# A change to a kernel

A Trainium2 kernel in raw Bass. Each change is traced through the code before it is run; then its result is given, and at the end why.

## The inputs

From the reference program:

~~~python
kernel_name = 'mk_rec_standalone_d1_rec_r8_c638b6'
~~~

The reference program's inputs, by name, type and shape:

~~~text
r_idx: int32 [2048, 26]
L0_rec_fm_emb: float32 [26, 12500, 16]
L0_rec_dnn_emb: float32 [26, 12500, 16]
L0_rec_lin_w: float32 [26, 12500]
L0_rec_fm_bias: float32 []
L0_rec_W1: float32 [416, 64]
L0_rec_b1: float32 [64]
L0_rec_W2: float32 [64, 32]
L0_rec_b2: float32 [32]
L0_rec_W3: float32 [32, 1]
L0_rec_b3: float32 [1]
L0_rec_Wf: float32 [2, 1]
L0_rec_bf: float32 [1]
~~~

## The kernel

This version passes the check below.

~~~python
from contextlib import ExitStack
import concourse.bass as bass
from concourse import mybir
P = 128
F32 = mybir.dt.float32
I32 = mybir.dt.int32
U32 = mybir.dt.uint32
ALU = mybir.AluOpType
ACT = mybir.ActivationFunctionType
AX = mybir.AxisListType
def deepfm_kernel(nc, r_idx, rows_dram, fm_bias, W1, b1, W2, b2, W3, b3, Wf, bf, out, V, DIRECT):
    B, F = r_idx.shape
    ROW = rows_dram.shape[1]
    D1, D2 = W2.shape
    E = W1.shape[0] // F
    TILES = B // P
    DNN, FM, FM_LIN = slice(0, E), slice(E, 2 * E), slice(E, ROW)
    TERMS = E + 2
    assert ROW == 2 * E + 1
    S = F - DIRECT
    GROUP = 4
    GROUPS = TILES // GROUP
    TOP = 8
    HEAD = 3
    REACH = S - HEAD
    ROUND = 8
    ROUNDS = -(-GROUP * REACH // ROUND)
    OVER_TILE = 1
    STRIDE_BITS = (F * V).bit_length()
    STRIDE = 1 << STRIDE_BITS
    assert TILES % GROUP == 0 and GROUP * STRIDE <= 1 << 24
    PER = P // E
    CHUNKS = [(f, min(PER, S - f)) for f in range(0, S, PER)] + [(S, DIRECT)]
    FULL = S // PER
    REST = (S - FULL * PER) * E
    SLAB = 32
    assert len(CHUNKS) == FULL + 2 and DIRECT <= PER and S <= SLAB and GROUP * SLAB == P
    with ExitStack() as ctx:
        def sb(name, shape, dt=F32):
            return ctx.enter_context(nc.sbuf_tensor(name, shape, dt))
        def bank(name, dt=F32):
            return ctx.enter_context(nc.psum_tensor(name, [P, 512], dt))
        def sem(name):
            return ctx.enter_context(nc.semaphore(name))
        key_base = sb("key_base", [P, GROUP, F])
        tile_no = sb("tile_no", [P, GROUP])
        ident = sb("ident", [P, P])
        last_dnn = sb("last_dnn", [P, S, E])
        last_terms = sb("last_terms", [P, GROUP, TERMS])
        last_square_sink = sb("last_square_sink", [P, E])
        w1 = sb("w1", [P, len(CHUNKS), D1])
        w2 = sb("w2", [D1, D2])
        w3 = sb("w3", [D2, 1])
        b1c = sb("b1c", [D1, 1])
        b2c = sb("b2c", [D2, 1])
        scal = sb("scal", [P, 5])
        fm_bias_c, b3_c, bf_c, wf0_c, wf1_c = (scal[:, i:i + 1] for i in range(5))
        const_c = sb("const_c", [P, 2])
        idx = sb("idx", [P, TILES, F], I32)
        capped = sb("capped", [P, TILES, F])
        wrap = sb("wrap", [P, TILES, F])
        value = sb("value", [P, TILES, F])
        based = sb("based", [P, TILES, F])
        key = sb("key", [P, TILES, F])
        direct_rows = sb("direct_rows", [P, TILES + GROUP, DIRECT], U32)
        keys = sb("keys", [P, TILES + GROUP, S])
        at_last = sb("at_last", [P, TILES, SLAB])
        at_last_t = sb("at_last_t", [P, GROUPS, P])
        last_count = sb("last_count", [P, TILES])
        beyond = sb("beyond", [P, TILES])
        left = sb("left", [P, TILES])
        over_length = sb("over_length", [P, GROUPS])
        longest = sb("longest", [GROUPS, 1])
        longest_row = sb("longest_row", [1, GROUPS])
        longest_i = sb("longest_i", [1, GROUPS], I32)
        so_far = sb("so_far", [1, GROUPS])
        zeros_row = sb("zeros_row", [1, GROUPS])
        over_count = sb("over_count", [1, GROUPS + 1], I32)
        first_length = sb("first_length", [1, GROUPS])
        first_end = sb("first_end", [1, GROUPS])
        first_count = sb("first_count", [1, GROUPS], I32)
        tile_keys = sb("tile_keys", [P, GROUP, S])
        top = sb("top", [P, GROUP, TOP])
        entry_key = sb("entry_key", [P, GROUP, TOP])
        entry_row = sb("entry_row", [P, GROUP, HEAD], U32)
        direct_row = sb("direct_row", [P, GROUP, DIRECT], U32)
        packed = sb("packed", [P, GROUP, HEAD + DIRECT, ROW])
        dnn_in = sb("dnn_in", [P, GROUP, F, E])
        tile_squares = sb("tile_squares", [P, GROUP])
        square_sink = sb("square_sink", [P, HEAD + DIRECT, E])
        pool_keys = sb("pool_keys", [P, GROUP, S])
        pool_keys_next = sb("pool_keys_next", [P, GROUP, S])
        over_top = sb("over_top", [P, ROUND])
        over_key = sb("over_key", [P, ROUND])
        over_top_i = sb("over_top_i", [P, ROUND], U32)
        over_row = sb("over_row", [P, ROUND], U32)
        over_tile = sb("over_tile", [P, ROUND], U32)
        over_of = sb("over_of", [P, GROUP, ROUND])
        over_packed = sb("over_packed", [P, ROUND, ROW])
        over_split = sb("over_split", [P, GROUP, E + 1, ROUND])
        over_squares = sb("over_squares", [P, GROUP, E, ROUND])
        round_terms = sb("round_terms", [P, GROUP, TERMS])
        dnn_t = [sb(f"dnn_t{i}", [P, len(CHUNKS), P]) for i in range(2)]
        h1 = sb("h1", [D1, P])
        h2 = sb("h2", [D2, P])
        head_terms = sb("head_terms", [P, TILES, TERMS])
        all_over_terms = sb("all_over_terms", [P, TILES, TERMS])
        last_share = sb("last_share", [P, TILES, TERMS])
        fetched_terms = sb("fetched_terms", [P, TILES, TERMS])
        terms = sb("terms", [P, TILES, TERMS])
        fm_sum_sq = sb("fm_sum_sq", [P, TILES, E])
        sq_of_sum = sb("sq_of_sum", [P, TILES])
        pair_diff = sb("pair_diff", [P, TILES])
        fm_out = sb("fm_out", [P, TILES])
        fm_part = sb("fm_part", [P, TILES])
        logit = sb("logit", [P, TILES])
        y = sb("y", [P, TILES])
        match = bank("match", I32)[:, 0:GROUP * HEAD * S].rearrange("p (q j f) -> p q j f", j=HEAD, f=S)
        OVER_HALF = ROUND // 2
        over_match = [bank(f"over_match{i}", I32)[:, 0:OVER_HALF * GROUP * REACH]
                      .rearrange("p (j q f) -> p j q f", q=GROUP, f=REACH) for i in range(2)]
        dnn_tp = [bank(f"dnn_tp{i}")[:].rearrange("p (c b) -> p c b", b=P) for i in range(2)]
        mask_ps = bank("mask_ps")[:].rearrange("p (c b) -> p c b", b=P)
        hidden_ps = bank("hidden_ps")
        h1_ps, h2_ps = hidden_ps[0:D1, 0:P], hidden_ps[0:D2, P:2 * P]
        ends_ps = bank("ends_ps")
        len_ps, dnn_ps = ends_ps[:, 0:P], ends_ps[:, P:P + TILES]
        direct_tp = len_ps
        share_ps = ends_ps[:, P + TILES:P + TILES + TILES * TERMS].rearrange("p (t n) -> p t n", n=TERMS)
        waits_over = sem("waits_over")
        idx_loaded = sem("idx_loaded")
        last_loaded = sem("last_loaded")
        w1_loaded = sem("w1_loaded")
        small_loaded = sem("small_loaded")
        base_made = sem("base_made")
        ident_made = sem("ident_made")
        cleared = sem("cleared")
        key_step = sem("key_step")
        at_last_made = sem("at_last_made")
        lengths_made = sem("lengths_made")
        lengths_t = sem("lengths_t")
        longest_made = sem("longest_made")
        longest_t = sem("longest_t")
        over_known = sem("over_known")
        last_terms_made = sem("last_terms_made")
        mask_t = sem("mask_t")
        mask_t_kept = sem("mask_t_kept")
        share_made = sem("share_made")
        share_kept = sem("share_kept")
        const_step = sem("const_step")
        group_step = sem("group_step")
        list_made = sem("list_made")
        over_list_made = sem("over_list_made")
        extra_list_made = sem("extra_list_made")
        direct_made = sem("direct_made")
        head_landed = [sem(f"head_landed{q}") for q in range(GROUP)]
        direct_landed = [sem(f"direct_landed{q}") for q in range(GROUP)]
        direct_put = sem("direct_put")
        over_landed = sem("over_landed")
        over_step = sem("over_step")
        defaults_set = sem("defaults_set")
        tile_placed = sem("tile_placed")
        transposed = sem("transposed")
        direct_transposed = sem("direct_transposed")
        dnn_t_kept = sem("dnn_t_kept")
        h1_done = sem("h1_done")
        h1_kept = sem("h1_kept")
        h2_done = sem("h2_done")
        h2_kept = sem("h2_kept")
        dnn_done = sem("dnn_done")
        end_step = sem("end_step")
        logit_done = sem("logit_done")
        y_done = sem("y_done")
        stored = sem("stored")
        def wait_alone(eng, semaphore, count):
            eng.wait_ge(semaphore, count)
            eng.sem_inc(waits_over, 1)
        block = ctx.enter_context(nc.Block())
        @block.sync
        def _(sp):
            sp.dma_start(idx[:], r_idx.rearrange("(p t) f -> p t f", p=P)).then_inc(idx_loaded, 16)
            last = rows_dram[1:F * V + 1, :].rearrange("(f v) r -> f v r", v=V)[:, V - 1, :]
            sp.dma_start(last_dnn[:], last[0:S, DNN].unsqueeze(0).broadcast_to([P, S, E])).then_inc(last_loaded, 16)
            sp.wait_ge(cleared, 1)
            for q in range(GROUP):
                sp.dma_start(last_terms[q * SLAB:q * SLAB + S, q, 0:E + 1], last[0:S, FM_LIN]).then_inc(last_loaded, 16)
            sp.dma_start(w1[:, 0:FULL, :], W1[0:FULL * P, :].rearrange("(c k) n -> k c n", k=P)
                         ).then_inc(w1_loaded, 16)
            sp.dma_start(w1[0:REST, FULL, :], W1[FULL * P:S * E, :]).then_inc(w1_loaded, 16)
            sp.dma_start(w1[0:DIRECT * E, FULL + 1, :], W1[S * E:F * E, :]).then_inc(w1_loaded, 16)
            sp.wait_ge(y_done, 1)
            sp.dma_start(out.rearrange("(p t) -> p t", p=P), y[:]).then_inc(stored, 16)
            sp.wait_ge(stored, 16)
        @block.gpsimd
        def _(pool):
            for q in range(GROUP):
                nc.gpsimd.iota(key_base[:, q, 0:S], [[V, S]], base=1 + q * STRIDE, channel_multiplier=0,
                               allow_small_or_imprecise_dtypes=True).then_inc(base_made, 1)
            nc.gpsimd.iota(key_base[:, :, S:F], [[0, GROUP], [V, DIRECT]], base=1 + S * V, channel_multiplier=0,
                           allow_small_or_imprecise_dtypes=True).then_inc(base_made, 1)
            nc.gpsimd.iota(tile_no[:], [[1, GROUP]], base=0, channel_multiplier=0,
                           allow_small_or_imprecise_dtypes=True).then_inc(base_made, 1)
            nc.gpsimd.memset(ident[:], 0.0).then_inc(ident_made, 1)
            pool.wait_ge(ident_made, 1)
            nc.gpsimd.affine_select(out=ident[:], in_=ident[:], compare_op=ALU.not_equal, fill=1.0, base=0,
                                    pattern=[[-1, P]], channel_multiplier=1).then_inc(ident_made, 1)
            def fetch(rows, numbers, semaphore):
                nc.gpsimd.indirect_dma_start(out=rows, out_offset=None, in_=rows_dram,
                                             in_offset=bass.IndirectOffsetOnAxis(ap=numbers, axis=0)
                                             ).then_inc(semaphore, 16)
            def fetch_head(g, q):
                wait_alone(pool, list_made, GROUP * g + q + 1)
                for j in range(HEAD):
                    fetch(packed[:, q, j, :], entry_row[:, q, j:j + 1], head_landed[q])
            def fetch_direct(g, q):
                wait_alone(pool, direct_made, GROUP * g + q + 1)
                for i in range(DIRECT):
                    fetch(packed[:, q, HEAD + i, :], direct_row[:, q, i:i + 1], direct_landed[q])
            def fetch_round(j, n):
                with pool.If(n > j):
                    fetch(over_packed[:, j, :], over_row[:, j:j + 1], over_landed)
                    if j + 1 < ROUND:
                        fetch_round(j + 1, n)
            with pool.Fori(0, GROUPS) as g:
                for q in range(GROUP):
                    if q == OVER_TILE:
                        pool.wait_ge(over_known, 2)
                        n = pool.value_load(longest_i[0:1, bass.ds(g, 1)], min_val=0, max_val=GROUP * REACH)
                        wait_alone(pool, over_list_made, g + 1)
                        fetch_round(0, n)
                        with pool.If(n > ROUND):
                            with pool.Fori(1, ROUNDS) as r:
                                with pool.If(n > r * ROUND):
                                    pool.wait_ge(extra_list_made, 1)
                                    pool.sem_clear(extra_list_made)
                                    fetch_round(0, n - r * ROUND)
                    if q == 0:
                        fetch_direct(g, q)
                        fetch_head(g, q)
                    else:
                        fetch_head(g, q)
                        fetch_direct(g, q)
        @block.vector
        def _(dve):
            steps = [0]
            def made(ins):
                ins.then_inc(key_step, 1)
                steps[0] += 1
                dve.wait_ge(key_step, steps[0])
            def make_keys(t0, t1):
                ts, n = slice(t0, t1), (t1 - t0) // GROUP
                made(nc.vector.tensor_scalar(capped[:, ts], idx[:, ts], float(V - 1), float(-V), ALU.min, ALU.max))
                nc.vector.tensor_tensor(based[:, ts].rearrange("p (g q) f -> p g (q f)", q=GROUP),
                                        capped[:, ts].rearrange("p (g q) f -> p g (q f)", q=GROUP),
                                        key_base[:].rearrange("p q f -> p (q f)").unsqueeze(1)
                                        .broadcast_to([P, n, GROUP * F]), ALU.add)
                made(nc.vector.tensor_scalar(wrap[:, ts], capped[:, ts], 0.0, float(V), ALU.is_lt, ALU.mult))
                nc.vector.tensor_tensor(value[:, ts], capped[:, ts], wrap[:, ts], ALU.add)
                made(nc.vector.tensor_tensor(key[:, ts], based[:, ts], wrap[:, ts], ALU.add))
                if t0 == 0:
                    nc.vector.tensor_copy(direct_row[:], key[:, 0:GROUP, S:F]).then_inc(direct_made, GROUP)
                else:
                    nc.vector.tensor_copy(direct_rows[:, ts], key[:, ts, S:F]).then_inc(key_step, 1)
                    steps[0] += 1
                made(nc.vector.scalar_tensor_tensor(out=keys[:, ts], in0=value[:, ts, 0:S], scalar=float(V - 1),
                                                    in1=key[:, ts, 0:S], op0=ALU.is_lt, op1=ALU.mult))
            def take_keys(q, t):
                return nc.vector.tensor_copy(tile_keys[:, q:q + 1, :], keys[:, bass.ds(t, 1), :])
            def find_top(q):
                return nc.vector.max(top[:, q, :], tile_keys[:, q, :])
            def make_entry_row(q):
                return nc.vector.tensor_scalar(entry_row[:, q, :], top[:, q, 0:HEAD], float(-q * STRIDE), 0.0,
                                               ALU.add, ALU.max)
            def make_entry_key(q):
                return nc.vector.tensor_scalar(entry_key[:, q, 0:HEAD], top[:, q, 0:HEAD], 0.5, None, ALU.max)
            def leave(q):
                return nc.vector.match_replace(pool_keys[:, q, :], entry_key[:, q, :], tile_keys[:, q, :], 0.0)
            def match_head(q):
                return nc.vector.tensor_tensor(match[:, q], tile_keys[:, q, :].unsqueeze(1).broadcast_to([P, HEAD, S]),
                                               entry_key[:, q, 0:HEAD].unsqueeze(2).broadcast_to([P, HEAD, S]),
                                               ALU.is_equal)
            def find_over_top():
                return nc.vector.max(over_top[:], pool_keys[:, :, 0:REACH])
            def over_top_to_int():
                return nc.vector.tensor_copy(over_top_i[:], over_top[:])
            def make_over_row():
                return nc.vector.tensor_scalar(over_row[:], over_top_i[:], STRIDE - 1, None, ALU.bitwise_and)
            def make_over_key():
                return nc.vector.tensor_scalar(over_key[:], over_top[:], 0.5, None, ALU.max)
            def make_over_tile():
                return nc.vector.tensor_scalar(over_tile[:], over_top_i[:], STRIDE_BITS, None,
                                               ALU.logical_shift_right)
            def make_over_of():
                return nc.vector.tensor_tensor(over_of[:], over_tile[:].unsqueeze(1).broadcast_to([P, GROUP, ROUND]),
                                               tile_no[:].unsqueeze(2).broadcast_to([P, GROUP, ROUND]), ALU.is_equal)
            def make_list(q, t):
                made(take_keys(q, t))
                made(find_top(q))
                make_entry_row(q).then_inc(list_made, 1)
                made(make_entry_key(q))
                leave(q).then_inc(key_step, 1)
                match_head(q).then_inc(key_step, 1)
                steps[0] += 2
            def match_over(j):
                return nc.vector.tensor_tensor(over_match[j // OVER_HALF][:, j % OVER_HALF], pool_keys[:, :, 0:REACH],
                                               over_key[:, j:j + 1].unsqueeze(2).broadcast_to([P, GROUP, REACH]),
                                               ALU.is_equal)
            def did(ins):
                ins.then_inc(group_step, 1)
                steps[0] += 1
                return steps[0]
            def after(step):
                dve.wait_ge(group_step, step)
            def place(q, j):
                m = S - j
                return nc.vector.copy_predicated(
                    dnn_in[:, q, 0:m, :], match[:, q][:, j, 0:m].unsqueeze(2).broadcast_to([P, m, E]),
                    packed[:, q, j, DNN].unsqueeze(1).broadcast_to([P, m, E]))
            def sum_head(t, q):
                return nc.vector.tensor_reduce(head_terms[:, bass.ds(t, 1), 0:E + 1],
                                               packed[:, q:q + 1, :, FM_LIN].rearrange("p q j e -> p q e j"),
                                               AX.X, ALU.add)
            def sum_squares(q):
                return nc.vector.tensor_tensor_reduce(out=square_sink[:], in0=packed[:, q, :, FM],
                                                      in1=packed[:, q, :, FM], scale=1.0, scalar=0.0,
                                                      op0=ALU.mult, op1=ALU.add,
                                                      accum_out=tile_squares[:, q:q + 1])
            def renew(g, q, placed):
                wait_alone(dve, direct_put, GROUP * g + q + 1)
                if q >= OVER_TILE:
                    wait_alone(dve, tile_placed, GROUP * g + q + 1)
                after(placed)
                make_entry_row(q).then_inc(list_made, 1)
                nc.vector.tensor_copy(direct_row[:, q:q + 1, :], direct_rows[:, bass.ds(GROUP * (g + 1) + q, 1), :]
                                      ).then_inc(direct_made, 1)
                did(match_head(q))
            def tile_steps(g, q):
                t, complete = GROUP * g + q, q >= OVER_TILE
                used = steps[0]
                wait_alone(dve, defaults_set, t + 1)
                wait_alone(dve, head_landed[q], 16 * HEAD * (g + 1))
                placed = 0
                for j in range(HEAD):
                    if j:
                        after(placed)
                    if j == HEAD - 1 and complete:
                        place(q, j).then_inc(tile_placed, 1)
                    else:
                        placed = did(place(q, j))
                    if j == 0:
                        keys_taken = did(take_keys(q, t + GROUP))
                    elif j == 1:
                        after(keys_taken)
                        top_found = did(find_top(q))
                after(top_found)
                entry_keyed = did(make_entry_key(q))
                if q == OVER_TILE - 1:
                    did(match_over(0))
                if q == OVER_TILE:
                    for p in range(OVER_TILE):
                        did(leave(p))
                if q:
                    renew(g, q - 1, used)
                if complete:
                    after(entry_keyed)
                    pool_left = did(leave(q))
                if q == GROUP - 1:
                    after(pool_left)
                    over_found = did(find_over_top())
                    after(over_found)
                    over_int = did(over_top_to_int())
                    after(over_int)
                    make_over_row().then_inc(over_list_made, 1)
                    did(make_over_key())
                    over_tiled = did(make_over_tile())
                    after(over_tiled)
                    did(make_over_of())
                wait_alone(dve, direct_landed[q], 16 * DIRECT * (g + 1))
                squared = did(sum_squares(q))
                did(sum_head(t, q))
                if q == GROUP - 1:
                    after(squared)
                    did(nc.vector.tensor_copy(head_terms[:, bass.ds(GROUP * g, GROUP), E + 1], tile_squares[:]))
            def sum_round(t, m, step, adding, final):
                into = round_terms[:] if adding else all_over_terms[:, bass.ds(t, GROUP), :]
                split, squares = over_split[:, :, :, 0:m], over_squares[:, :, :, 0:m]
                dve.wait_ge(over_step, step)
                nc.vector.tensor_tensor(split, over_packed[:, 0:m, FM_LIN].rearrange("p j e -> p e j").unsqueeze(1)
                                        .broadcast_to([P, GROUP, E + 1, m]),
                                        over_of[:, :, 0:m].unsqueeze(2).broadcast_to([P, GROUP, E + 1, m]), ALU.mult
                                        ).then_inc(over_step, 1)
                dve.wait_ge(over_step, step + 1)
                nc.vector.tensor_tensor(squares, split[:, :, 0:E, :], split[:, :, 0:E, :], ALU.mult
                                        ).then_inc(over_step, 1)
                nc.vector.tensor_reduce(into[:, :, 0:E + 1], split, AX.X, ALU.add).then_inc(over_step, 1)
                dve.wait_ge(over_step, step + 3)
                last = nc.vector.tensor_reduce(into[:, :, E + 1], squares, AX.XY, ALU.add)
                if final:
                    last.then_inc(tile_placed, OVER_TILE)
                else:
                    last.then_inc(over_step, 1)
                    dve.wait_ge(over_step, step + 4)
            def place_over(j, step):
                nc.vector.copy_predicated(
                    dnn_in[:, :, 0:REACH, :],
                    over_match[j // OVER_HALF][:, j % OVER_HALF].unsqueeze(3).broadcast_to([P, GROUP, REACH, E]),
                    over_packed[:, j, DNN].unsqueeze(1).unsqueeze(1).broadcast_to([P, GROUP, REACH, E])
                ).then_inc(over_step, 1)
                if j + 1 == ROUND:
                    return step + 1
                match_over(j + 1).then_inc(over_step, 1)
                return step + 2
            def extra_rounds(g, n):
                before = dve.value_load(over_count[0:1, bass.ds(g, 1)], min_val=0, max_val=16 * TILES * REACH)
                mine = all_over_terms[:, bass.ds(GROUP * g, GROUP), :]
                with dve.Fori(1, ROUNDS) as r:
                    with dve.If(n > r * ROUND):
                        dve.sem_clear(over_step)
                        nc.vector.match_replace(pool_keys_next[:, :, 0:REACH], over_top[:],
                                                pool_keys[:, :, 0:REACH], 0.0).then_inc(over_step, 1)
                        dve.wait_ge(over_step, 1)
                        nc.vector.tensor_copy(pool_keys[:, :, 0:REACH], pool_keys_next[:, :, 0:REACH]
                                              ).then_inc(over_step, 1)
                        dve.wait_ge(over_step, 2)
                        find_over_top().then_inc(over_step, 1)
                        dve.wait_ge(over_step, 3)
                        over_top_to_int().then_inc(over_step, 1)
                        dve.wait_ge(over_step, 4)
                        make_over_row().then_inc(extra_list_made, 1)
                        make_over_key().then_inc(over_step, 1)
                        make_over_tile().then_inc(over_step, 1)
                        dve.wait_ge(over_step, 6)
                        make_over_of().then_inc(over_step, 1)
                        match_over(0).then_inc(over_step, 1)
                        with dve.If(n > r * ROUND + ROUND):
                            wait_alone(dve, over_landed, before + 16 * ROUND * (r + 1))
                        with dve.Else():
                            wait_alone(dve, over_landed, before + 16 * n)
                        dve.wait_ge(over_step, 8)
                        place_round(g, 1, n - r * ROUND, place_over(0, 8), adding=True)
                        dve.sem_clear(over_step)
                        nc.vector.tensor_tensor(mine, mine, round_terms[:], ALU.add).then_inc(over_step, 1)
                        dve.wait_ge(over_step, 1)
            def place_round(g, j, n, step, adding=False):
                if j == ROUND:
                    if adding:
                        sum_round(GROUP * g, j, step, adding, final=False)
                    else:
                        with dve.If(n > ROUND):
                            sum_round(GROUP * g, j, step, adding, final=False)
                            extra_rounds(g, n)
                            dve.sem_inc(tile_placed, OVER_TILE)
                        with dve.Else():
                            sum_round(GROUP * g, j, step, adding, final=True)
                    return
                with dve.If(n > j):
                    dve.wait_ge(over_step, step)
                    place_round(g, j + 1, n, place_over(j, step), adding)
                with dve.Else():
                    sum_round(GROUP * g, j, step, adding, final=not adding)
            def place_overflow(g, n, target):
                placed = steps[0]
                wait_alone(dve, defaults_set, GROUP * (g + 1))
                with dve.If(n > 0):
                    wait_alone(dve, over_landed, target)
                    after(placed)
                    place_round(g, 1, n, place_over(0, 0))
                with dve.Else():
                    after(placed)
                    nc.vector.memset(round_terms[:], 0.0).then_inc(over_step, 1)
                    dve.wait_ge(over_step, 1)
                    nc.vector.tensor_copy(all_over_terms[:, bass.ds(GROUP * g, GROUP), :], round_terms[:]
                                          ).then_inc(tile_placed, OVER_TILE)
            nc.vector.memset(last_terms[:], 0.0).then_inc(cleared, 1)
            nc.vector.memset(keys[:, TILES:TILES + GROUP, :], 0.0)
            nc.vector.memset(direct_rows[:, TILES:TILES + GROUP, :], 0)
            dve.wait_ge(base_made, GROUP + 2)
            dve.wait_ge(idx_loaded, 16)
            nc.vector.memset(entry_key[:], -1.0)
            make_keys(0, GROUP)
            make_list(0, 0)
            nc.vector.memset(at_last[:], 0.0).then_inc(cleared, 1)
            make_keys(GROUP, TILES)
            make_list(1, 1)
            dve.wait_ge(cleared, 2)
            nc.vector.tensor_scalar(at_last[:, :, 0:S], value[:, :, 0:S], float(V - 1), None, ALU.is_equal
                                    ).then_inc(at_last_made, 1)
            dve.wait_ge(at_last_made, 1)
            made(nc.vector.tensor_reduce(last_count[:], at_last[:], AX.X, ALU.add))
            made(nc.vector.tensor_scalar(beyond[:], last_count[:], -1.0, float(S - HEAD), ALU.mult, ALU.add))
            made(nc.vector.tensor_scalar(left[:], beyond[:], 0.0, None, ALU.max))
            nc.vector.tensor_reduce(over_length[:], left[:].rearrange("p (g q) -> p g q", q=GROUP), AX.X, ALU.add
                                    ).then_inc(lengths_made, 1)
            make_list(2, 2)
            make_list(3, 3)
            dve.wait_ge(key_step, steps[0])
            made(find_over_top())
            made(over_top_to_int())
            make_over_row().then_inc(over_list_made, 1)
            made(make_over_key())
            made(make_over_tile())
            made(make_over_of())
            dve.wait_ge(lengths_t, 1)
            nc.vector.tensor_reduce(longest[:], len_ps[0:GROUPS, :], AX.X, ALU.max).then_inc(longest_made, 1)
            nc.vector.memset(zeros_row[:], 0.0)
            nc.vector.memset(over_count[:], 0)
            dve.wait_ge(longest_t, 1)
            nc.vector.tensor_copy(longest_i[:], len_ps[0:1, 0:GROUPS]).then_inc(over_known, 1)
            made(nc.vector.tensor_copy(longest_row[:], len_ps[0:1, 0:GROUPS]))
            made(nc.vector.tensor_tensor_scan(so_far[:], longest_row[:], zeros_row[:], 0.0, ALU.add, ALU.add))
            made(nc.vector.tensor_scalar(over_count[:, 1:GROUPS + 1], so_far[:], 16.0, None, ALU.mult))
            made(nc.vector.tensor_scalar(first_length[:], longest_row[:], float(ROUND), 16.0, ALU.min, ALU.mult))
            made(nc.vector.tensor_tensor(first_end[:], first_length[:], over_count[:, 0:GROUPS], ALU.add))
            nc.vector.tensor_scalar(first_count[:], first_end[:], 1.0, None, ALU.max).then_inc(over_known, 1)
            dve.wait_ge(small_loaded, 16 * 8)
            nc.vector.tensor_scalar(const_c[:, 0:1], b3_c, wf1_c, bf_c, ALU.mult, ALU.add).then_inc(const_step, 1)
            dve.wait_ge(const_step, 1)
            nc.vector.tensor_scalar(const_c[:, 1:2], fm_bias_c, wf0_c, const_c[:, 0:1], ALU.mult, ALU.add
                                    ).then_inc(const_step, 1)
            dve.wait_ge(over_known, 2)
            with dve.Fori(0, GROUPS) as g:
                steps[0] = 0
                n = dve.value_load(longest_i[0:1, bass.ds(g, 1)], min_val=0, max_val=GROUP * REACH)
                target = dve.value_load(first_count[0:1, bass.ds(g, 1)], min_val=1, max_val=16 * TILES * REACH)
                for q in range(GROUP):
                    if q == OVER_TILE:
                        place_overflow(g, n, target)
                    tile_steps(g, q)
                renew(g, GROUP - 1, steps[0])
                after(steps[0])
                dve.sem_clear(over_step)
                dve.sem_clear(group_step)
            def ended(n, ins):
                ins.then_inc(end_step, 1)
                dve.wait_ge(end_step, n)
            dve.wait_ge(share_kept, 1)
            ended(1, nc.vector.tensor_tensor(fetched_terms[:], all_over_terms[:], last_share[:], ALU.add))
            ended(2, nc.vector.tensor_tensor(terms[:], fetched_terms[:], head_terms[:], ALU.add))
            ended(3, nc.vector.tensor_tensor(fm_sum_sq[:], terms[:, :, 0:E], terms[:, :, 0:E], ALU.mult))
            ended(4, nc.vector.tensor_reduce(sq_of_sum[:], fm_sum_sq[:], AX.X, ALU.add))
            ended(5, nc.vector.tensor_tensor(pair_diff[:], sq_of_sum[:], terms[:, :, E + 1], ALU.subtract))
            ended(6, nc.vector.scalar_tensor_tensor(out=fm_out[:], in0=pair_diff[:], scalar=0.5, in1=terms[:, :, E],
                                                    op0=ALU.mult, op1=ALU.add))
            dve.wait_ge(const_step, 2)
            ended(7, nc.vector.tensor_scalar(fm_part[:], fm_out[:], wf0_c, const_c[:, 1:2], ALU.mult, ALU.add))
            dve.wait_ge(dnn_done, TILES)
            nc.vector.scalar_tensor_tensor(out=logit[:], in0=dnn_ps, scalar=wf1_c, in1=fm_part[:],
                                           op0=ALU.mult, op1=ALU.add).then_inc(logit_done, 1)
        @block.tensor
        def _(pe):
            pe.wait_ge(ident_made, 2)
            pe.wait_ge(at_last_made, 1)
            for g in range(GROUPS):
                last = nc.tensor.transpose(mask_ps[:, g, :],
                                           at_last[:, g * GROUP:(g + 1) * GROUP, :].rearrange("p t f -> p (t f)"),
                                           ident[:])
            last.then_inc(mask_t, 1)
            pe.wait_ge(lengths_made, 1)
            nc.tensor.transpose(len_ps[0:GROUPS, :], over_length[:], ident[:]).then_inc(lengths_t, 1)
            pe.wait_ge(longest_made, 1)
            nc.tensor.transpose(len_ps[0:1, 0:GROUPS], longest[:], ident[0:GROUPS, 0:GROUPS]).then_inc(longest_t, 1)
            pe.wait_ge(over_known, 2)
            pe.wait_ge(last_terms_made, GROUP)
            pe.wait_ge(mask_t_kept, 1)
            for g in range(GROUPS):
                last = nc.tensor.matmul(share_ps[:, g * GROUP:(g + 1) * GROUP, :].rearrange("p t n -> p (t n)"),
                                        lhsT=at_last_t[:, g, :], rhs=last_terms[:].rearrange("p q n -> p (q n)"),
                                        start=True, stop=True)
            last.then_inc(share_made, 1)
            pe.wait_ge(share_kept, 1)
            pe.wait_ge(w1_loaded, 48)
            pe.wait_ge(small_loaded, 16 * 8)
            with pe.Fori(0, GROUPS) as g:
                for q in range(GROUP):
                    t, k = GROUP * g + q, q % 2
                    pe.wait_ge(tile_placed, t + 1)
                    for c, (f, n) in enumerate(CHUNKS[:-1]):
                        last = nc.tensor.transpose(dnn_tp[k][0:n * E, c, :],
                                                   dnn_in[:, q, f:f + n, :].rearrange("p f e -> p (f e)"), ident[:])
                    last.then_inc(transposed, 1)
                    wait_alone(pe, direct_put, t + 1)
                    nc.tensor.transpose(direct_tp[0:DIRECT * E, :],
                                        dnn_in[:, q, S:F, :].rearrange("p f e -> p (f e)"), ident[:]
                                        ).then_inc(direct_transposed, 1)
                    for c, (f, n) in enumerate(CHUNKS):
                        if c == 0:
                            wait_alone(pe, dnn_t_kept, 3 * t + 1)
                        elif c >= FULL:
                            wait_alone(pe, dnn_t_kept, 3 * t + 2 + c - FULL)
                        last = nc.tensor.matmul(h1_ps, lhsT=w1[0:n * E, c, :], rhs=dnn_t[k][0:n * E, c, :],
                                                start=c == 0, stop=c == len(CHUNKS) - 1)
                    last.then_inc(h1_done, 1)
                    wait_alone(pe, h1_kept, t + 1)
                    nc.tensor.matmul(h2_ps, lhsT=w2[:], rhs=h1[:], start=True, stop=True).then_inc(h2_done, 1)
                    pe.wait_ge(h2_kept, t + 1)
                    nc.tensor.matmul(dnn_ps[:, bass.ds(t, 1)], lhsT=h2[:], rhs=w3[:], start=True, stop=True
                                     ).then_inc(dnn_done, 1)
        @block.scalar
        def _(act):
            nc.scalar.preload_act_table(ACT.Sigmoid)
            act.dma_start(w2[:], W2).then_inc(small_loaded, 16)
            act.dma_start(w3[:], W3).then_inc(small_loaded, 16)
            act.dma_start(b1c[:], b1.unsqueeze(1)).then_inc(small_loaded, 16)
            act.dma_start(b2c[:], b2.unsqueeze(1)).then_inc(small_loaded, 16)
            act.dma_start(fm_bias_c, fm_bias.unsqueeze(0).broadcast_to([P, 1])).then_inc(small_loaded, 16)
            act.dma_start(b3_c, b3.unsqueeze(0).broadcast_to([P, 1])).then_inc(small_loaded, 16)
            act.dma_start(bf_c, bf.unsqueeze(0).broadcast_to([P, 1])).then_inc(small_loaded, 16)
            act.dma_start(scal[:, 3:5], Wf.rearrange("a b -> b a").broadcast_to([P, 2])).then_inc(small_loaded, 16)
            def set_defaults(q):
                nc.scalar.copy(dnn_in[:, q, 0:S, :], last_dnn[:]).then_inc(defaults_set, 1)
            act.wait_ge(last_loaded, 16 * (GROUP + 1))
            for q in range(GROUP):
                set_defaults(q)
            for q in range(GROUP):
                fields = slice(q * SLAB, q * SLAB + S)
                nc.scalar.activation(last_square_sink[fields, :], last_terms[fields, q, 0:E], ACT.Square,
                                     accum_out=last_terms[fields, q, E + 1:TERMS]).then_inc(last_terms_made, 1)
            act.wait_ge(mask_t, 1)
            nc.scalar.copy(at_last_t[:], mask_ps).then_inc(mask_t_kept, 1)
            act.wait_ge(share_made, 1)
            nc.scalar.copy(last_share[:], share_ps).then_inc(share_kept, 1)
            act.wait_ge(small_loaded, 16 * 8)
            with act.Fori(0, GROUPS) as g:
                for q in range(GROUP):
                    t, k = GROUP * g + q, q % 2
                    wait_alone(act, direct_landed[q], 16 * DIRECT * (g + 1))
                    nc.scalar.copy(dnn_in[:, q, S:F, :], packed[:, q, HEAD:HEAD + DIRECT, DNN]
                                   ).then_inc(direct_put, 1)
                    act.wait_ge(transposed, t + 1)
                    nc.scalar.copy(dnn_t[k][:, 0:FULL, :], dnn_tp[k][:, 0:FULL, :]).then_inc(dnn_t_kept, 1)
                    nc.scalar.copy(dnn_t[k][0:REST, FULL, :], dnn_tp[k][0:REST, FULL, :]).then_inc(dnn_t_kept, 1)
                    act.wait_ge(direct_transposed, t + 1)
                    nc.scalar.copy(dnn_t[k][0:DIRECT * E, FULL + 1, :], direct_tp[0:DIRECT * E, :]
                                   ).then_inc(dnn_t_kept, 1)
                    set_defaults(q)
                    act.wait_ge(h1_done, t + 1)
                    nc.scalar.activation(h1[:], h1_ps, ACT.Relu, bias=b1c[:, 0:1]).then_inc(h1_kept, 1)
                    act.wait_ge(h2_done, t + 1)
                    nc.scalar.activation(h2[:], h2_ps, ACT.Relu, bias=b2c[:, 0:1]).then_inc(h2_kept, 1)
            act.wait_ge(logit_done, 1)
            nc.scalar.activation(y[:], logit[:], ACT.Sigmoid).then_inc(y_done, 1)
DIRECT_FIELDS = (1, 20, 21, 22)
_NAMES = ["r_idx", "rows", "fm_bias", "W1", "b1", "W2", "b2", "W3", "b3", "Wf", "bf"]
def kernel(**inputs):
    import numpy as np
    import concourse.bacc as bacc
    from concourse.bass_utils import run_bass_kernel_spmd
    given = {n: np.asarray(inputs[n if n == "r_idx" else "L0_rec_" + n]) for n in _NAMES if n != "rows"}
    dnn_emb, fm_emb, lin_w = (np.asarray(inputs["L0_rec_" + n]) for n in ("dnn_emb", "fm_emb", "lin_w"))
    F, V, E = dnn_emb.shape
    order = [f for f in range(F) if f not in DIRECT_FIELDS] + list(DIRECT_FIELDS)
    dnn_emb, fm_emb, lin_w = dnn_emb[order], fm_emb[order], lin_w[order]
    given["r_idx"] = given["r_idx"][:, order]
    given["W1"] = given["W1"].reshape(F, E, -1)[order].reshape(F * E, -1)
    rows = np.zeros((1 + F * V, 2 * E + 1), dnn_emb.dtype)
    rows[1:] = np.concatenate([dnn_emb, fm_emb, lin_w[:, :, None]], axis=2).reshape(F * V, 2 * E + 1)
    given["rows"] = rows
    given["fm_bias"] = given["fm_bias"].reshape(1)
    nc = bacc.Bacc("TRN2", target_bir_lowering=False, num_devices=1)
    arrays, args = {}, []
    for name in _NAMES:
        a = np.ascontiguousarray(given[name])
        arrays[f"in_{name}"] = a
        args.append(nc.dram_tensor(f"in_{name}", a.shape, mybir.dt.from_np(a.dtype), kind="ExternalInput").ap())
    B = given["r_idx"].shape[0]
    args.append(nc.dram_tensor("out", (B,), F32, kind="ExternalOutput").ap())
    deepfm_kernel(nc, *args, V, len(DIRECT_FIELDS))
    r = run_bass_kernel_spmd(nc, [arrays], core_ids=[0])
    return r.results[0]["out"]
~~~

## The check

Each version is built for the chip and then run in the instruction-level simulator with its race detector on. The run must end, and the outputs must be finite and agree with the reference within bounds. A version can fail by a data race, a semaphore race, a deadlock, NaN or inf, wrong values, a read of memory that it has not written, or a refusal by the build. The simulator fills memory that was never written with NaN and refuses most reads of bytes that still belong to an earlier tile. The race detector takes semaphore waits and drains, with what follows from them, as order. Queue order serves between TensorE's matmuls and transposes, except in the row-tile case below; on another engine it does not order a compute instruction's write after an earlier compute instruction's read, whatever the distance. It also counts as data races, when nothing orders them, two engines on one PSUM bank and 32-partition quadrant, reads included; two matmuls from different row tiles of one tiling mode into one bank and quadrant; and two Pool instructions in which different Q7 cores both read or both write the same 16 partitions, the cores being counted from each operand's start partition. A wait on an engine's compute instruction covers its earlier compute instructions. Most reads of SBUF or PSUM bytes last written under another tensor's name are refused, padding included.

## Change 1, to the kernel above

~~~diff
--- before.py
+++ after.py
@@ -61,7 +61,6 @@
         wrap = sb("wrap", [P, TILES, F])
         value = sb("value", [P, TILES, F])
         based = sb("based", [P, TILES, F])
-        key = sb("key", [P, TILES, F])
         direct_rows = sb("direct_rows", [P, TILES + GROUP, DIRECT], U32)
         keys = sb("keys", [P, TILES + GROUP, S])
         at_last = sb("at_last", [P, TILES, SLAB])
@@ -121,8 +120,8 @@
                       .rearrange("p (j q f) -> p j q f", q=GROUP, f=REACH) for i in range(2)]
         dnn_tp = [bank(f"dnn_tp{i}")[:].rearrange("p (c b) -> p c b", b=P) for i in range(2)]
         mask_ps = bank("mask_ps")[:].rearrange("p (c b) -> p c b", b=P)
-        hidden_ps = bank("hidden_ps")
-        h1_ps, h2_ps = hidden_ps[0:D1, 0:P], hidden_ps[0:D2, P:2 * P]
+        h1_ps = bank("h1_ps")[0:D1, 0:P]
+        h2_ps = mask_ps[0:D2, 0, :]
         ends_ps = bank("ends_ps")
         len_ps, dnn_ps = ends_ps[:, 0:P], ends_ps[:, P:P + TILES]
         direct_tp = len_ps
@@ -224,7 +223,7 @@
             with pool.Fori(0, GROUPS) as g:
                 for q in range(GROUP):
                     if q == OVER_TILE:
-                        pool.wait_ge(over_known, 2)
+                        pool.wait_ge(over_known, 1)
                         n = pool.value_load(longest_i[0:1, bass.ds(g, 1)], min_val=0, max_val=GROUP * REACH)
                         wait_alone(pool, over_list_made, g + 1)
                         fetch_round(0, n)
@@ -247,23 +246,19 @@
                 ins.then_inc(key_step, 1)
                 steps[0] += 1
                 dve.wait_ge(key_step, steps[0])
-            def make_keys(t0, t1):
-                ts, n = slice(t0, t1), (t1 - t0) // GROUP
+            def make_values(ts):
                 made(nc.vector.tensor_scalar(capped[:, ts], idx[:, ts], float(V - 1), float(-V), ALU.min, ALU.max))
-                nc.vector.tensor_tensor(based[:, ts].rearrange("p (g q) f -> p g (q f)", q=GROUP),
-                                        capped[:, ts].rearrange("p (g q) f -> p g (q f)", q=GROUP),
-                                        key_base[:].rearrange("p q f -> p (q f)").unsqueeze(1)
-                                        .broadcast_to([P, n, GROUP * F]), ALU.add)
                 made(nc.vector.tensor_scalar(wrap[:, ts], capped[:, ts], 0.0, float(V), ALU.is_lt, ALU.mult))
-                nc.vector.tensor_tensor(value[:, ts], capped[:, ts], wrap[:, ts], ALU.add)
-                made(nc.vector.tensor_tensor(key[:, ts], based[:, ts], wrap[:, ts], ALU.add))
-                if t0 == 0:
-                    nc.vector.tensor_copy(direct_row[:], key[:, 0:GROUP, S:F]).then_inc(direct_made, GROUP)
-                else:
-                    nc.vector.tensor_copy(direct_rows[:, ts], key[:, ts, S:F]).then_inc(key_step, 1)
-                    steps[0] += 1
-                made(nc.vector.scalar_tensor_tensor(out=keys[:, ts], in0=value[:, ts, 0:S], scalar=float(V - 1),
-                                                    in1=key[:, ts, 0:S], op0=ALU.is_lt, op1=ALU.mult))
+                return nc.vector.tensor_tensor(value[:, ts], capped[:, ts], wrap[:, ts], ALU.add)
+            def make_based(ts, groups):
+                return nc.vector.tensor_tensor(
+                    based[:, ts].rearrange("p (g q) f -> p g (q f)", q=GROUP),
+                    value[:, ts].rearrange("p (g q) f -> p g (q f)", q=GROUP),
+                    key_base[:].rearrange("p q f -> p (q f)").unsqueeze(1).broadcast_to([P, groups, GROUP * F]),
+                    ALU.add)
+            def make_keys(ts):
+                return nc.vector.scalar_tensor_tensor(out=keys[:, ts], in0=value[:, ts, 0:S], scalar=float(V - 1),
+                                                      in1=based[:, ts, 0:S], op0=ALU.is_lt, op1=ALU.mult)
             def take_keys(q, t):
                 return nc.vector.tensor_copy(tile_keys[:, q:q + 1, :], keys[:, bass.ds(t, 1), :])
             def find_top(q):
@@ -293,14 +288,14 @@
             def make_over_of():
                 return nc.vector.tensor_tensor(over_of[:], over_tile[:].unsqueeze(1).broadcast_to([P, GROUP, ROUND]),
                                                tile_no[:].unsqueeze(2).broadcast_to([P, GROUP, ROUND]), ALU.is_equal)
-            def make_list(q, t):
-                made(take_keys(q, t))
-                made(find_top(q))
-                make_entry_row(q).then_inc(list_made, 1)
-                made(make_entry_key(q))
-                leave(q).then_inc(key_step, 1)
-                match_head(q).then_inc(key_step, 1)
-                steps[0] += 2
+            def make_lists(qs):
+                for step in (lambda q: take_keys(q, q)), find_top, make_entry_key:
+                    for q in qs:
+                        last = step(q)
+                        if q == qs[-1]:
+                            made(last)
+                for q in qs:
+                    make_entry_row(q).then_inc(list_made, 1)
             def match_over(j):
                 return nc.vector.tensor_tensor(over_match[j // OVER_HALF][:, j % OVER_HALF], pool_keys[:, :, 0:REACH],
                                                over_key[:, j:j + 1].unsqueeze(2).broadcast_to([P, GROUP, REACH]),
@@ -474,15 +469,17 @@
             nc.vector.memset(last_terms[:], 0.0).then_inc(cleared, 1)
             nc.vector.memset(keys[:, TILES:TILES + GROUP, :], 0.0)
             nc.vector.memset(direct_rows[:, TILES:TILES + GROUP, :], 0)
+            nc.vector.memset(at_last[:], 0.0)
+            made(nc.vector.memset(entry_key[:], -1.0))
             dve.wait_ge(base_made, GROUP + 2)
             dve.wait_ge(idx_loaded, 16)
-            nc.vector.memset(entry_key[:], -1.0)
-            make_keys(0, GROUP)
-            make_list(0, 0)
-            nc.vector.memset(at_last[:], 0.0).then_inc(cleared, 1)
-            make_keys(GROUP, TILES)
-            make_list(1, 1)
-            dve.wait_ge(cleared, 2)
+            first, rest = slice(0, GROUP), slice(GROUP, TILES)
+            made(make_values(first))
+            made(make_based(first, 1))
+            nc.vector.tensor_copy(direct_row[:], based[:, first, S:F]).then_inc(direct_made, GROUP)
+            made(make_keys(first))
+            make_lists([0])
+            made(make_values(rest))
             nc.vector.tensor_scalar(at_last[:, :, 0:S], value[:, :, 0:S], float(V - 1), None, ALU.is_equal
                                     ).then_inc(at_last_made, 1)
             dve.wait_ge(at_last_made, 1)
@@ -491,17 +488,27 @@
             made(nc.vector.tensor_scalar(left[:], beyond[:], 0.0, None, ALU.max))
             nc.vector.tensor_reduce(over_length[:], left[:].rearrange("p (g q) -> p g q", q=GROUP), AX.X, ALU.add
                                     ).then_inc(lengths_made, 1)
-            make_list(2, 2)
-            make_list(3, 3)
-            dve.wait_ge(key_step, steps[0])
+            make_lists(range(1, GROUP))
+            dve.wait_ge(lengths_t, 1)
+            nc.vector.tensor_reduce(longest[:], len_ps[0:GROUPS, :], AX.X, ALU.max).then_inc(longest_made, 1)
+            for q in range(GROUP):
+                last = leave(q)
+            made(last)
             made(find_over_top())
             made(over_top_to_int())
             make_over_row().then_inc(over_list_made, 1)
             made(make_over_key())
+            dve.wait_ge(longest_t, 1)
+            nc.vector.tensor_copy(longest_i[:], len_ps[0:1, 0:GROUPS]).then_inc(over_known, 1)
             made(make_over_tile())
             made(make_over_of())
-            dve.wait_ge(lengths_t, 1)
-            nc.vector.tensor_reduce(longest[:], len_ps[0:GROUPS, :], AX.X, ALU.max).then_inc(longest_made, 1)
+            for q in range(GROUP):
+                last = match_head(q)
+            made(last)
+            made(make_based(rest, GROUPS - 1))
+            nc.vector.tensor_copy(direct_rows[:, rest], based[:, rest, S:F]).then_inc(key_step, 1)
+            steps[0] += 1
+            made(make_keys(rest))
             nc.vector.memset(zeros_row[:], 0.0)
             nc.vector.memset(over_count[:], 0)
             dve.wait_ge(longest_t, 1)
@@ -549,16 +556,16 @@
         @block.tensor
         def _(pe):
             pe.wait_ge(ident_made, 2)
+            pe.wait_ge(lengths_made, 1)
+            nc.tensor.transpose(len_ps[0:GROUPS, :], over_length[:], ident[:]).then_inc(lengths_t, 1)
+            pe.wait_ge(longest_made, 1)
+            nc.tensor.transpose(len_ps[0:1, 0:GROUPS], longest[:], ident[0:GROUPS, 0:GROUPS]).then_inc(longest_t, 1)
             pe.wait_ge(at_last_made, 1)
             for g in range(GROUPS):
                 last = nc.tensor.transpose(mask_ps[:, g, :],
                                            at_last[:, g * GROUP:(g + 1) * GROUP, :].rearrange("p t f -> p (t f)"),
                                            ident[:])
             last.then_inc(mask_t, 1)
-            pe.wait_ge(lengths_made, 1)
-            nc.tensor.transpose(len_ps[0:GROUPS, :], over_length[:], ident[:]).then_inc(lengths_t, 1)
-            pe.wait_ge(longest_made, 1)
-            nc.tensor.transpose(len_ps[0:1, 0:GROUPS], longest[:], ident[0:GROUPS, 0:GROUPS]).then_inc(longest_t, 1)
             pe.wait_ge(over_known, 2)
             pe.wait_ge(last_terms_made, GROUP)
             pe.wait_ge(mask_t_kept, 1)
@@ -570,6 +577,13 @@
             pe.wait_ge(share_kept, 1)
             pe.wait_ge(w1_loaded, 48)
             pe.wait_ge(small_loaded, 16 * 8)
+            def second_layer(t):
+                wait_alone(pe, h1_kept, t + 1)
+                nc.tensor.matmul(h2_ps, lhsT=w2[:], rhs=h1[:], start=True, stop=True).then_inc(h2_done, 1)
+            def output_layer(t):
+                pe.wait_ge(h2_kept, t + 1)
+                nc.tensor.matmul(dnn_ps[:, bass.ds(t, 1)], lhsT=h2[:], rhs=w3[:], start=True, stop=True
+                                 ).then_inc(dnn_done, 1)
             with pe.Fori(0, GROUPS) as g:
                 for q in range(GROUP):
                     t, k = GROUP * g + q, q % 2
@@ -582,6 +596,8 @@
                     nc.tensor.transpose(direct_tp[0:DIRECT * E, :],
                                         dnn_in[:, q, S:F, :].rearrange("p f e -> p (f e)"), ident[:]
                                         ).then_inc(direct_transposed, 1)
+                    if q:
+                        second_layer(t - 1)
                     for c, (f, n) in enumerate(CHUNKS):
                         if c == 0:
                             wait_alone(pe, dnn_t_kept, 3 * t + 1)
@@ -590,11 +606,11 @@
                         last = nc.tensor.matmul(h1_ps, lhsT=w1[0:n * E, c, :], rhs=dnn_t[k][0:n * E, c, :],
                                                 start=c == 0, stop=c == len(CHUNKS) - 1)
                     last.then_inc(h1_done, 1)
-                    wait_alone(pe, h1_kept, t + 1)
-                    nc.tensor.matmul(h2_ps, lhsT=w2[:], rhs=h1[:], start=True, stop=True).then_inc(h2_done, 1)
-                    pe.wait_ge(h2_kept, t + 1)
-                    nc.tensor.matmul(dnn_ps[:, bass.ds(t, 1)], lhsT=h2[:], rhs=w3[:], start=True, stop=True
-                                     ).then_inc(dnn_done, 1)
+                    if q:
+                        output_layer(t - 1)
+                    if q == GROUP - 1:
+                        second_layer(t)
+                        output_layer(t)
         @block.scalar
         def _(act):
             nc.scalar.preload_act_table(ACT.Sigmoid)
@@ -620,6 +636,9 @@
             act.wait_ge(share_made, 1)
             nc.scalar.copy(last_share[:], share_ps).then_inc(share_kept, 1)
             act.wait_ge(small_loaded, 16 * 8)
+            def second_relu(t):
+                act.wait_ge(h2_done, t + 1)
+                nc.scalar.activation(h2[:], h2_ps, ACT.Relu, bias=b2c[:, 0:1]).then_inc(h2_kept, 1)
             with act.Fori(0, GROUPS) as g:
                 for q in range(GROUP):
                     t, k = GROUP * g + q, q % 2
@@ -632,11 +651,13 @@
                     act.wait_ge(direct_transposed, t + 1)
                     nc.scalar.copy(dnn_t[k][0:DIRECT * E, FULL + 1, :], direct_tp[0:DIRECT * E, :]
                                    ).then_inc(dnn_t_kept, 1)
-                    set_defaults(q)
+                    if q:
+                        second_relu(t - 1)
                     act.wait_ge(h1_done, t + 1)
                     nc.scalar.activation(h1[:], h1_ps, ACT.Relu, bias=b1c[:, 0:1]).then_inc(h1_kept, 1)
-                    act.wait_ge(h2_done, t + 1)
-                    nc.scalar.activation(h2[:], h2_ps, ACT.Relu, bias=b2c[:, 0:1]).then_inc(h2_kept, 1)
+                    set_defaults(q)
+                    if q == GROUP - 1:
+                        second_relu(t)
             act.wait_ge(logit_done, 1)
             nc.scalar.activation(y[:], logit[:], ACT.Sigmoid).then_inc(y_done, 1)
 DIRECT_FIELDS = (1, 20, 21, 22)
~~~

### Trace

1. The hunks in order.
 - `key` goes; `based` now holds the full key.
 - `hidden_ps` is split: `h1_ps` gets its own bank, and `h2_ps` becomes `mask_ps[0:D2, 0, :]`.
 - Pool waits `over_known` >= 1 instead of 2.
 - `make_keys` is split into `make_values`, `make_based`, `make_keys`.
 - `make_list` becomes `make_lists(qs)`, without `leave` and `match_head`.
 - The DVE preamble is reordered: the `at_last` memset is early, `cleared` gets one increment, the length chain comes earlier, and keys for tiles 4.. come last.
 - PE does the length transposes before the mask transposes.
 - PE and ACT pipeline layers two and three by one tile; `set_defaults` moves after the h1 Relu.

2. Banks and shapes. `nc.scalar.copy(at_last_t[:], mask_ps)` pairs [P, GROUPS, P] with [P, 4, P], so GROUPS = 4 and TILES = 16. The banks are match, over_match0/1, dnn_tp0/1, mask_ps, h1_ps and ends_ps: eight, as many as exist. SBUF shrinks by `key`. The view `mask_ps[0:D2, 0, :]` is [D2, 128], the shape of w2.T @ h1, inside one bank. ACT reads what PE wrote there under the same tensor name.

3. Key arithmetic. The old key was (capped + key_base) + wrap; the new one is (capped + wrap) + key_base. All are integers kept under 2^24 by the assert, so the fp32 result is the same. For `first`, `based[:, 0:4]` is rearranged to one group against groups = 1; for `rest`, 12 tiles give three groups against GROUPS - 1 = 3. Shapes close.

4. DVE preamble up to the first list. `made(nc.vector.memset(entry_key[:], -1.0))` waits on an instruction after the memsets of keys' tail, direct_rows' tail and at_last, so all are covered. Capped, wrap and value are each waited on before use. `made(make_based(first, 1))` precedes the direct_row copy and the keys. With `make_lists([0])`, take_keys, find_top and make_entry_key are each waited on, then make_entry_row raises list_made to 1. entry_key slots 3..7 keep -1, written after a wait. Nothing reads unwritten bytes.

5. Does removing `dve.wait_ge(cleared, 2)` leave the `at_last` is_equal unordered after its memset? The wait from step 4 covers it. `cleared` has only the last_terms increment left, and SP asks for 1. That closes, and the count is even cleaner.

6. `make_lists(range(1, GROUP))`: for each of three steps the last q = 3 instruction is waited on, covering q = 1 and 2. The keys for tiles 1..3 came from `make_keys(first)`. list_made reaches 4. Then `leave(0..3)` reads tile_keys and entry_key, all waited on, and writes pool_keys; only the last has made, which covers the others. find_over_top, over_top_to_int and make_over_key follow with waits. make_over_tile reads over_top_i and make_over_of reads over_tile, both after waits. `match_head(0..3)` ends in made, so the first loop `place` finds match complete.

7. Loop reads of late keys. tile_steps(0, 0) runs `take_keys(0, 4)`, reading keys of tile 4. `made(make_keys(rest))` comes before the loop, and the direct_rows copy before it carries a counted key_step increment (steps[0] += 1), so that wait covers both. The write of `top` by find_top in the loop follows the preamble make_entry_row reads: q = 0 is covered by made(make_values(rest)), and 1..3 by made after leave. The loop's writes over tile_keys and entry_key follow made(match_head).

8. Length chain and bank ends_ps. PE: wait lengths_made, transpose into len_ps, lengths_t. DVE reads it for longest, longest_made. PE transposes the [4,1] into len_ps, longest_t. DVE copies longest_i (over_known 1) and later longest_row. Does PE touch ends_ps meanwhile? After longest_t it writes only mask_ps, then `pe.wait_ge(over_known, 2)` stands before share_ps. The second over_known comes from first_count, after longest_row's made. No two engines meet on that bank. No cycle either: DVE waits lengths_t after raising lengths_made, and PE's mask work no longer stands before it.

9. Pool's `over_known` >= 1: can a different increment meet it? The first increment is on longest_i's copy; the second follows several waited DVE instructions. The first must therefore come first, and it is the writer of what value_load reads. over_row has its own over_list_made. first_count is read only by DVE after its wait for 2. Closed.

10. mask_ps reuse. PE writes the masks, ACT copies all of it with mask_t_kept, and PE waits `mask_t_kept` >= 1 before the loop. The h2 matmul is later; no conflict.

11. PE/ACT first trips. t = 0: PE does dnn transposes, direct transpose, h1 matmuls, h1_done = 1. ACT: three dnn_t copies, Relu h1 (h1_kept = 1), set_defaults(0). t = 1: PE transposes, waits direct_put 2, direct transpose, second_layer(0) on h1_kept 1, h2_done = 1; h1 matmuls need dnn_t_kept 4..6. ACT: its three copies, then second_relu(0) on h2_done 1, then waits h1_done 2. PE h1_done = 2, then output_layer(0) on h2_kept 1. No circular wait: ACT's copies precede second_relu, and PE's second_layer precedes its dnn_t_kept waits.
 At t = 3: second_layer(2), h1, output_layer(2), second_layer(3) on h1_kept 4, output_layer(3) on h2_kept 4; ACT runs Relu h1, set_defaults(3), second_relu(3). t = 4 (q = 0) skips both, correctly. t = 15 ends like t = 3 and dnn_done reaches 16.

12. Hazards in that pipeline.
 - h1_ps: h1 matmuls of t overwrite after second_layer(t-1) waited h1_kept t; at q = 0 the previous group's end did.
 - h1: ACT writes on h1_done t+1, later on PE than second_layer(t-1)'s read.
 - h2: second_relu(t-1) waits h2_done t, whose matmul follows output_layer(t-2) on PE; the Trainium skill states that matmuls start and complete in program order.
 - h2_ps: second_layer(t-1) follows output_layer(t-2), which waited for h2_kept t-1, ACT's read.
 - dnn_t[k]: ACT at t has already waited h1_done t, past the reader at t-2.

13. ends_ps in the loop is the sharpest point: direct_tp and dnn_ps share it, and output_layer(t-1) now writes it in trip t, right after ACT's read of direct_tp for t. The last chunk waits `dnn_t_kept` 3t + 3, raised by that very ACT copy, before the h1 matmul and so before output_layer. ACT is off the bank. start=True clears written bits in the bank, but no group is left open there: dnn columns and transposes are single instructions and the data stays.

14. Later set_defaults. ACT writes dnn_in[:, q, 0:S] after h1_done t+1, later than the transposes. DVE's place waits defaults_set. For place_overflow in group g = 1 it needs 8: initial 4 plus t = 0..3, the last after h1_done 4, which needs tile_placed 4, all from DVE's group 0. No dependence on group 1, so no deadlock.

15. Weighing: every moved read has a wait that covers its writer, each semaphore count matches, and no bank is shared at one time. The riskiest new access is output_layer(t-1) writing ends_ps in a trip where ACT reads direct_tp; `wait_alone(pe, dnn_t_kept, 3 * t + 2 + c - FULL)` closes it. The forecast is a pass.

Verdict before the run: it passes the check (chance of passing: 88 in 100).

### Result

The version failed with a data race.

~~~text
RaceCondition: Single-core race (core 0)
WRITE(longest_i) without proper synchronization with prior op READ(longest_i) which is Pool_sequencer instruction #41, but this WRITE is only synchronized with Pool_sequencer instructions through #20.
Prior Instruction I-116 :  PL TensorLoad out=[R[Pool_tmp_load_longest_i_113]] in=[dt.int32@longest_i_set:R[Pool_tmp_114][[4, 1], [1, 1]], dt.int32@longest_i_set:R[Pool_tpb_base_hi][[4, 1], [1, 1]]] 
Current Instruction I-435 : DVE TensorCopy wait:S[longest_t]>=1 out=[dt.int32@longest_i_set:[[4, 1], [1, 4]]] in=[dt.float32@ends_ps_set:[[512, 1], [1, 4]]]  update:S[over_known]++1
~~~

## Trying a fix

The message names I-435, a DVE copy into `longest_i` that raises `over_known`, and I-116, the Pool `TensorLoad` of `longest_i`. That load is Pool_sequencer #41, while the write is synchronized only through #20. Change 1 adds an early copy after `made(make_over_key())` but leaves the old one after `memset(over_count[:], 0)`. With Pool's wait cut to `over_known` >= 1, the first copy releases the load, and the second then overwrites `longest_i` unguarded. The second also makes the count 2 before `longest_row` and `first_count`, so waits for 2 end too soon, including PE's before `share_ps` on the same bank. This repair leaves one writer and two increments. Deleting the later copy keeps the early release; restoring Pool's 2 would undo it.

~~~diff
--- before.py
+++ after.py
@@ -513,5 +513,4 @@
             nc.vector.memset(over_count[:], 0)
             dve.wait_ge(longest_t, 1)
-            nc.vector.tensor_copy(longest_i[:], len_ps[0:1, 0:GROUPS]).then_inc(over_known, 1)
             made(nc.vector.tensor_copy(longest_row[:], len_ps[0:1, 0:GROUPS]))
             made(nc.vector.tensor_tensor_scan(so_far[:], longest_row[:], zeros_row[:], 0.0, ALU.add, ALU.add))
~~~

With one copy left, `longest_i` is written once before Pool's load, and `over_known` reaches 2 only with `first_count`, so PE and the DVE loop again wait for the whole chain. `longest_row` still reads `len_ps` after `longest_t`. No count or allocation grows. The remaining risk is a second fault hidden in the reordered layers, above all on `ends_ps`; the `dnn_t_kept`, `h1_kept` and `h2_kept` waits appear to close it. A pass is likely. Chance of passing: 88 in 100.

The patched version passed the check.

The run confirms that with one copy of `longest_i` left the check passes; the patched version was not run on a chip. Deleting the copy cures the fault and keeps Pool's early release, so no part of the change is given up. The second `dve.wait_ge(longest_t, 1)` stays and is redundant. The early end of PE's wait for 2 was never reported by a run; it rests on the code.

## Why change 1 failed

The rule, in the message, is that a write must be synchronized with a prior read. A wait on `longest_t` that is already met orders nothing after Pool's read. Before the change, `longest_i` had one copy and Pool waited for 2, so no write followed the load.

The second copy rewrites identical values, since nothing changes `len_ps` between the copies, so the reported pair alone probably leaves a chip's result intact. The bank conflict is different: the PSUM page of the Trainium skill says a TensorE write meeting a VectorE read in one bank and quadrant raises an error and can corrupt the read. Whether timing reaches it was not run.

The trace in hindsight. Step 8 went wrong: "The second over_known comes from first_count, after longest_row's made." Step 9 is right that the first increment is on `longest_i`'s copy and comes first, but its "Closed." is false: it never asked whether `longest_i` is written again after Pool is released. Both steps took the copy as moved. The diff removes no such line: its `+` copy stands earlier, while `dve.wait_ge(longest_t, 1)` ends that hunk as context, and the kernel continues with the original copy.

Listing every `then_inc(over_known, 1)` after applying the diff gives three. The same count disproves step 8's "No two engines meet on that bank": PE's wait for 2 no longer covers the `longest_row` read.

Step 15's "each semaphore count matches" and "no bank is shared at one time" fall with it. DVE's own wait for 2 is also met early, but `dve.wait_ge(const_step, 1)` comes after `first_count` and covers it. In the patched version two increments remain, and step 8's sentence about `first_count` becomes true.

To carry over. When a change issues an instruction earlier or lowers a wait threshold, apply the diff and recount every increment of that semaphore and every writer of the guarded buffer, checking that the old instruction was removed, or that one left in place is counted by the waits and its write is ordered after the reads already released.
